# A change to a kernel

A Trainium2 kernel in raw Bass. Each change is traced through the code before it is run; then its result is given, and at the end why.

## The inputs

From the reference program:

~~~python
kernel_name = 'mk_seq_preln_d1_jaxref_r4_6d8ef3'
~~~

The reference program's inputs, by name, type and shape:

~~~text
L0_attn_x: float32 [8, 512, 512]
L0_attn_Wq: float32 [512, 512]
L0_attn_Wk: float32 [128, 512]
L0_attn_Wv: float32 [128, 512]
L0_attn_memory: float32 [128, 128]
L0_attn_memory_norm: float32 [128, 1]
L0_attn_memory_weight: float32 [1]
L0_ffn_router_w: float32 [16, 512]
L0_ffn_e_bias: float32 [16]
L0_ffn_gate_up_proj: float32 [16, 384, 512]
L0_ffn_down_proj: float32 [16, 512, 192]
L0_ffn_shared_gate_w: float32 [192, 512]
L0_ffn_shared_up_w: float32 [192, 512]
L0_ffn_shared_down_w: float32 [512, 192]
~~~

## The kernel

This version passes the check below. Parts that the changes do not touch are left out, as marked.

~~~python
from contextlib import ExitStack
import numpy as np
import concourse.bass as bass
from concourse import mybir
ALU = mybir.AluOpType
ACT = mybir.ActivationFunctionType
F32 = mybir.dt.float32
BF16 = mybir.dt.bfloat16
U32 = mybir.dt.uint32
I32 = mybir.dt.int32
AX_X = mybir.AxisListType.X
P = 128
D = 512
DC = D // P
SEQ = 512
NQ = 4
NH = 8
DH = 16
UT = 256
EPS = 1e-5
E = 16
K = 4
I = 192
# ... lines 24 to 26 left out
RW = 529
CW = D
# ... lines 29 to 34 stand in the diff
    return stride, E * stride
def attention(nc, T, io, shared, keep, scratch):
    x, wq, wk, wv, memory, memory_norm, memory_weight, router_w, e_bias = io
    NU = T // UT
    ctx = ExitStack()
    def sb(name, shape, dt=F32):
        return ctx.enter_context(nc.sbuf_tensor(name, shape, dt))
# ... lines 42 to 49 stand in the diff
    before = sb("before", [P, P], BF16)
    ones = sb("ones", [P, P], BF16)
    gate = sb("gate", [P, 4])
    half = sb("half", [P, 2])
    x_sb = sb("x_sb", [P, 2, 2, D])
    xn = sb("xn", [P, 2, D])
    xnT = sb("xnT", [P, DC, UT])
    stats = sb("stats", [P, 2, 6])
    mv = sb("mv", [P, 2, 2])
    rs = sb("rs", [P, 4, 2])
    qf = sb("qf", [P, NQ + 1, UT])
    rest = sb("rest", [P, NQ + 1, UT])
# ... lines 62 to 68 stand in the diff
    ks = sb("ks", [P, 4, SEQ], BF16)
    vs = sb("vs", [P, 4, 4, 32])
    prob = sb("prob", [P, 4, NQ, SEQ])
    mx = sb("mx", [P, 2, 16])
    mb = sb("mb", [P, 2, 2, 16], BF16)
    mT = sb("mT", [32, 2, P], BF16)
# ... lines 75 to 78 left out
    x2 = sb("x2", [P, 2, D])
# ... lines 80 to 83 left out
    mv2 = sb("mv2", [P, 2, 2])
    rs2 = sb("rs2", [P, 4, 2])
# ... lines 86 to 96 left out
    ps_max = ctx.enter_context(nc.psum_tensor("ps_max", [P, 2, 2, SEQ], F32))
    ps_exp = ctx.enter_context(nc.psum_tensor("ps_exp", [P, 2, SEQ], F32))
    ps_pv = ctx.enter_context(nc.psum_tensor("ps_pv", [P, SEQ], F32))
    ps_misc = ctx.enter_context(nc.psum_tensor("ps_misc", [P, SEQ], F32))
    misc_b = ps_misc[:, :].bitcast(BF16)
    identf, iota16, iotap, ebase, cnt, zero = (keep[k] for k in ("identf", "iota16", "iotap", "ebase", "cnt", "zero"))
    QK, XM, SUM, XN2, XS = (scratch[k] for k in ("QK", "XM", "SUM", "XN2", "XS"))
    X2 = SUM[0][0:T].rearrange("(u t p) d -> u t p d", t=2, p=P)
    s_w = sem("s_weights")
# ... lines 106 to 113 left out
    s_mv = sem("s_mean_var")
    s_rst = sem("s_rstd_steps")
    s_rstd = sem("s_rstd")
    s_xn = sem("s_xn")
    s_xnTp = sem("s_xnT_in_psum")
    s_xnT = sem("s_xnT")
    s_proj = sem("s_proj_in_psum")
    s_qf = sem("s_qkv_in_sbuf")
    s_v = sem("s_v")
    s_eq = sem("s_exp_q")
    s_eq1 = sem("s_exp_q_minus_1")
    s_sig = sem("s_sigma")
# ... lines 126 to 132 stand in the diff
    s_xmst = sem("s_xm_stored")
    s_stage = [sem(f"s_head_staged{k}") for k in range(4)]
# ... lines 135 to 139 left out
    s_mT = sem("s_maxT")
    s_mrow = [sem(f"s_max_rows{k}") for k in range(4)]
# ... lines 142 to 148 left out
    s_o = sem("s_o")
    s_misc = sem("s_misc_free")
# ... lines 151 to 157 left out
    s_mv2 = sem("s_mean_var2")
    s_rst2 = sem("s_rstd2_steps")
    s_rstd2 = sem("s_rstd2")
    s_xn2 = sem("s_xn2")
# ... lines 162 to 176 left out
    ROUTER = 13
    SLOTS = 6
# ... lines 179 to 188 stand in the diff
                with eng.Fori(0, repeats) as r:
# ... lines 190 to 208 stand in the diff
        return lo <= g < hi if isinstance(g, int) else True
    NG = 4 * NB
    block = ctx.enter_context(nc.Block())
    @block.sync
    def _(sp):
        def wait(s, n):
# ... lines 215 to 221 stand in the diff
            sp.dma_start(x_sb[:, bass.ds(a % 2, 1)], rows[:, bass.ds(a, 1), :, :]).then_inc(s_x, 16)
        def stage_head(b, k, g):
            if not (isinstance(g, int) and g < 4):
# ... lines 225 to 227 left out
            src = QK[bass.ds(b, 1), k]
            q = src[:, 0:NQ].rearrange("o q r t -> (o r) q t")
            kk = src[:, NQ].rearrange("o r t -> (o r) t")
            for to, n in ((0, 3), (3, 2), (5, 1)):
# ... lines 232 to 242 stand in the diff
                    wait(s_x2, 2 * c)
                wait(s_xmst, 16 * c + 16)
                sp.dma_start(xm_sb[:], XM[bass.ds(c, 1)].rearrange("o t p d -> (o p) t d")).then_inc(s_xml, 16)
            if a is not None:
                if not (isinstance(a, int) and a == 0):
                    store_xm(a - 1)
# ... lines 249 to 256 stand in the diff
            sp.dma_start(X2[bass.ds(c, 1)].rearrange("o t p d -> (o p) t d"), x2[:]).then_inc(s_x2st, 16)
        def store_xn2(c):
            wait(s_xn2, 2 * c + 2)
# ... lines 260 to 289 stand in the diff
        sp.dma_start(iotap[:], scratch["c_iotap"]).then_inc(s_const, 16)
        sp.dma_start(rest[:, 0, 0:P], scratch["c_before"]).then_inc(s_const, 16)
        sp.dma_start(gate[:, 0:1], memory_weight.partition_broadcast(P)).then_inc(s_const, 16)
# ... lines 293 to 306 stand in the diff
    def _(pool):
        def wait(s, n):
            pool.wait_ge(s, n)
            pool.sem_inc(s_plg, 1)
        def copy(out, in_):
            return pool.tensor_scalar(out, in_, 1.0, 0.0, ALU.mult, ALU.add)
# ... lines 313 to 325 left out
        def rstd(u, mv_, rs_, ready, steps, done):
# ... lines 327 to 331 left out
            wait(steps, 5 * u + 2)
            pool.tensor_tensor(rs_[:, 2, :], rs_[:, 0, :], rs_[:, 1, :], ALU.mult).then_inc(steps, 1)
            wait(steps, 5 * u + 3)
            pool.tensor_tensor(rs_[:, 2, :], rs_[:, 2, :], rs_[:, 1, :], ALU.mult).then_inc(steps, 1)
            wait(steps, 5 * u + 4)
# ... lines 337 to 359 stand in the diff
            if k == 0:
                wait(s_v, 2 * (b // 2) + 2)
            src = v_all[:, bass.ds((b // 2) * 4, 4), bass.ds((b % 2) * 4 * DH + k * DH, DH)]
            pool.tensor_copy(vs[:, k, :, 0:DH], src).then_inc(s_vs, 1)
        def scatter(c):
            wait(s_slot, c + 1)
            wait(s_xn2, 2 * c + 2)
            for t in range(2):
                for j in range(K):
# ... lines 369 to 432 stand in the diff
                               ACT.Copy).then_inc(s_xn2T, 1)
            def exp_logits():
# ... lines 435 to 445 stand in the diff
                    act.wait_ge(s_sc, n + 1)
                    if q == 0 and not (isinstance(g, int) and g < 3):
                        act.wait_ge(s_pv, 4 * g + s - 11)
                    act.activation(prob[:, s, q], ps_exp[:, q % 2], ACT.Exp, scale=SCALE).then_inc(s_exp, 1)
            def oT_out(g):
                act.wait_ge(s_pv, 4 * g - 8)
                if not (isinstance(g, int) and g == 3):
                    act.wait_ge(s_otp, g - 3)
                act.activation(oT[:], ps_pv[:], ACT.Copy).then_inc(s_oT, 1)
            def mT_out(g, k):
                act.wait_ge(s_mTp, g)
                if not (isinstance(g, int) and g < 3):
# ... lines 458 to 478 stand in the diff
        dve.memset(ks[ROWS:ROWS + 32, :, :], 1.0).then_inc(s_cst, 1)
        dve.memset(cnt[:], 0.0).then_inc(s_cst, 1)
        dve.wait_ge(s_gate, 1)
        dve.tensor_scalar(gate[:, 2:3], gate[:, 1:2], 1.0, None, ALU.add).then_inc(s_gate, 1)
# ... lines 483 to 489 left out
        dve.tensor_copy(identb[:], identf[:]).then_inc(s_cst, 1)
        dve.tensor_copy(before[:], rest[:, 0, 0:P]).then_inc(s_cst, 1)
        dve.tensor_scalar(tokf[:, 0:1], iotap[:], 1.0, None, ALU.mult)
        dve.tensor_scalar(tokf[:, 1:2], iotap[:], float(P), None, ALU.add).then_inc(s_tok, 1)
        dve.wait_ge(s_tok, 1)
# ... lines 495 to 543 stand in the diff
                if not (isinstance(c, int) and c == 0):
                    dve.wait_ge(s_x2st, 32 * c)
                for hf in range(2):
                    ring = (2 * (c // 2) + hf) % 8
# ... lines 548 to 554 stand in the diff
                stats_of(c, t, x2[:, t], stats2, mv2, s_bn2, s_mv2)
            def c_norm(t):
# ... lines 557 to 563 stand in the diff
            def router():
                if isinstance(c, int) and c == 0:
                    dve.wait_ge(s_eb, 48)
                dve.wait_ge(s_el, c + 1)
                link(dve.tensor_scalar(rt[:, 2], rt[:, 0], 1.0, None, ALU.add), 1)
                link(dve.reciprocal(rt[:, 1], rt[:, 2]), 2)
                link(dve.tensor_tensor(rt[:, 2], rt[:, 1], eb_sb[:, :].unsqueeze(1).to_broadcast([P, 2, E]), ALU.add), 3)
            def best():
# ... lines 572 to 575 left out
            def chosen():
# ... lines 577 to 589 left out
            def ranks_of():
# ... lines 591 to 594 left out
            def slots():
# ... lines 596 to 598 left out
                link2(dve.tensor_tensor(rk[:, 1], rk[:, 0], ebase[:, :].unsqueeze(1).to_broadcast([P, 2, E]), ALU.add), 4)
                link2(dve.tensor_tensor(mw[:], mk[:], rk[:, 1].unsqueeze(2).to_broadcast([P, 2, K, E]), ALU.mult), 5)
                link2(dve.tensor_reduce(slotf[:], mw[:], AX_X, ALU.add), 6)
                last = isinstance(c, int) and c == NU - 1
                if not (last or isinstance(c, int) and c == 0):
# ... lines 604 to 620 stand in the diff
                if not (isinstance(g, int) and g < 3):
                    dve.wait_ge(s_mTp, g - 2)
                dve.tensor_scalar(mb[:, j, 0], mx[:, j], -1.0, None, ALU.mult).then_inc(s_mh, 1)
                dve.wait_ge(s_mh, g)
                dve.scalar_tensor_tensor(mb[:, j, 1], mx[:, j], -1.0, mb[:, j, 0], ALU.mult, ALU.subtract).then_inc(s_mb, 1)
            def maxima(g, k, s, p):
                dve.wait_ge(s_maxp, 8 * g + 2 * s + p + 1)
                dve.tensor_reduce(mx[:, k % 2, 4 * s + 2 * p:4 * s + 2 * p + 2], ps_max[:, p], AX_X,
                                  ALU.max).then_inc(s_maxd, 1)
            def o_out(g, k):
                v = ps_misc[:, :].rearrange("p (n e) -> p n e", e=32)
                dve.wait_ge(s_otp, g - 2)
                dve.reciprocal(rec[:, :].unsqueeze(2), v[:, :, DH:DH + 1]).then_inc(s_rec, 1)
                dve.wait_ge(s_rec, g - 2)
                kk = (k + 1) % 4
# ... lines 636 to 714 stand in the diff
                set_free(s_xn2T, 2 * c + t + 1)
            def c_logits():
                if isinstance(c, int) and c == 0:
                    pe.wait_ge(s_eb, 48)
                free_misc()
                pe.wait_ge(s_xn2T, 2 * c + 2)
                for t in range(2):
                    for i in range(DC):
                        mm = pe.matmul(ps_misc[:, t * E:(t + 1) * E], xn2T[:, i, t * P:(t + 1) * P], rw_sb[:, i],
# ... lines 724 to 726 left out
            def c_rank():
                free_misc()
                pe.wait_ge(s_mkb, c + 1)
                for to, terms in enumerate((((before, 0),), ((before, 1), (ones, 0)), ((ones, 0), (ones, 1)))):
                    for n, (m, t) in enumerate(terms):
                        mm = pe.matmul(ps_misc[:, to * E:(to + 1) * E], m[:], mkb[:, t], start=(n == 0),
# ... lines 733 to 749 stand in the diff
                if s == 0 and p == 0:
                    pe.wait_ge(s_stage[k], STAGED * (b + 1))
                for i in range(2):
                    st = 2 * p + i
                    mm = pe.matmul(ps_max[:, p, i], qs[0:ROWS, k, s, st * P:(st + 1) * P], ks[0:ROWS, k], start=True,
# ... lines 755 to 767 left out
            def pv(g, kk, t, n):
                pe.wait_ge(s_exp, 4 * n + 4)
                if t == 0:
                    if not (isinstance(g, int) and g == 2):
                        pe.wait_ge(s_oT, g - 2)
                    pe.wait_ge(s_vs, g - 1)
                for q in range(NQ):
                    mm = pe.matmul(ps_pv[32 * q:32 * q + 32, :], vs[:, kk, t], prob[:, t, q], start=(t == 0), stop=(t == 3))
                mm.then_inc(s_pv, 1)
            def max_T(g, k):
                free_misc()
                pe.wait_ge(s_mb, g)
                pe.transpose(misc_b[0:32, 0:P], mb[:, (k + 1) % 2].rearrange("p a n -> p (a n)"), identb[:]).then_inc(s_mTp, 1)
                set_free(s_mT, g)
            def o_T(g):
                free_misc()
                pe.wait_ge(s_oT, g - 2)
                for i in range(4):
# ... lines 786 to 815 stand in the diff
    NT = T // P
# ... lines 817 to 827 left out
    def sb(name, shape, dt=F32):
        return ctx.enter_context(nc.sbuf_tensor(name, shape, dt))
    def sem(name):
        return ctx.enter_context(nc.semaphore(name))
    identf, iota16, iotap, ebase, cnt, zero = (keep[k] for k in ("identf", "iota16", "iotap", "ebase", "cnt", "zero"))
# ... lines 833 to 858 left out
    ps_x = ctx.enter_context(nc.psum_tensor("ps_x", [P, 2, DC, P], F32))
    ps_gu = ctx.enter_context(nc.psum_tensor("ps_gu", [P, 2, D], F32))
    ps_h = ctx.enter_context(nc.psum_tensor("ps_h", [P, DC, P], F32))
    ps_y = ctx.enter_context(nc.psum_tensor("ps_y", [P, 2, D], F32))
# ... lines 863 to 928 left out
        def wait(s, n):
            sp.wait_ge(s, n)
            sp.sem_inc(s_spg, 1)
# ... lines 932 to 971 left out
        first = [Pair(h, 0, h) for h in range(2)]
# ... lines 973 to 982 left out
        def wait(s, n):
            pool.wait_ge(s, n)
            pool.sem_inc(s_plg, 1)
# ... lines 986 to 1021 left out
        def body(before, pair, following, later):
            if before.exists and before.kind == ROUTED:
                add_rows(before)
# ... lines 1025 to 1074 left out
        def body(before, pair, following, later):
            silu(pair)
            if following.exists:
                x_out(following)
            if before.exists and not before.late:
                y_out(before)
            if before.exists and before.kind == SHARED and not before.late:
                store(before)
# ... lines 1083 to 1086 left out
        steps = [0]
# ... lines 1088 to 1253 left out
    NU = T // UT
# ... lines 1255 to 1284 left out
def kept(nc, ctx, T):
    def sb(name, shape, dt=F32):
        return ctx.enter_context(nc.sbuf_tensor(name, shape, dt))
    return {"identf": sb("identf", [P, P]), "iota16": sb("iota16", [P, E]), "iotap": sb("iotap", [P, 1]),
            "ebase": sb("ebase", [P, E]), "cnt": sb("cnt", [P, 1, E]), "zero": sb("zero", [P, RW]),
            "last_rows": sb("last_rows", [P, 2, RW]), "last_slots": sb("last_slots", [P, 2, K], U32),
            "sgu": sb("sgu_sb", [P, DC, 2 * I]), "sdn": sb("sdn_sb", [P, D]), "sdnr": sb("sdnr_sb", [P, D])}
def kernel(L0_attn_x, L0_attn_Wq, L0_attn_Wk, L0_attn_Wv, L0_attn_memory, L0_attn_memory_norm, L0_attn_memory_weight,
# ... lines 1293 to 1300 left out
    B, S, _ = x.shape
# ... lines 1302 to 1329 left out
~~~

## The check

Each version is built for the chip and then run in the instruction-level simulator with its race detector on. The run must end, and the outputs must be finite and agree with the reference within bounds. A version can fail by a data race, a semaphore race, a deadlock, NaN or inf, wrong values, a read of memory that it has not written, or a refusal by the build. The simulator fills memory that was never written with NaN and refuses most reads of bytes that still belong to an earlier tile.

## Change 1, to the kernel above

~~~diff
--- before.py
+++ after.py
@@ -29,6 +29,7 @@
 TOK = D + E
 ROWS = 6 * DH
 MROWS = 2
+MEM = 3
 SCALE = 1.0 / float(np.sqrt(np.float32(DH)))
 def sizes(T):
     stride = T + P
@@ -42,8 +43,7 @@
     def sem(name):
         return ctx.enter_context(nc.semaphore(name))
     w_sb = sb("w_sb", [P, DC, D + 2 * P])
-    mem_sb = sb("mem_sb", [P, P])
-    memn_sb = sb("memn_sb", [P, 1])
+    mem_sb = sb("mem_sb", [P, P + 1])
     rw_sb = sb("rw_sb", [P, DC, E])
     eb_sb = sb("eb_sb", [P, E])
     identb = sb("identb", [P, P], BF16)
@@ -62,7 +62,7 @@
     parts = sb("parts", [P, NQ + 1, PARTS, UT], BF16)
     sg = sb("sg", [P, NQ, UT])
     sig = sb("sig", [P, NQ, UT])
-    rn = sb("rn", [P, 2, 2, NQ])
+    rn = sb("rn", [P, 2, MEM])
     am = sb("am", [P, 2, D])
     v_all = sb("v_all", [P, T // P, P])
     qs = sb("qs", [P, 4, NQ, SEQ], BF16)
@@ -126,7 +126,7 @@
     s_split = sem("s_split_steps")
     s_parts = sem("s_parts")
     s_qk = sem("s_qk_stored")
-    s_den = sem("s_mem_norm_in_psum")
+    s_memw = sem("s_memory_weighted")
     s_rn = sem("s_mem_norm_steps")
     s_amp = sem("s_mem_in_psum")
     s_am = sem("s_mem_read")
@@ -179,10 +179,10 @@
     NB = NU
     PHASES = [(0, None, None, 2), (2, 0, None, 1), (3, 1, None, 2), (5, 3, 0, 1), (6, 4, 1, NU - 7), (NU - 1, NB - 3, NU - 6, 1),
               (None, NB - 2, NU - 5, 1), (None, NB - 1, NU - 4, 1), (None, NB, NU - 3, 1), (None, None, NU - 2, 2)]
-    def phases(eng, body, pair):
+    def phases(eng, body, first, last):
         for a0, b0, c0, repeats in PHASES:
             if b0 is None:
-                pair([[None if i is None else i + n for i in (a0, None, c0)] for n in range(2)])
+                first() if c0 is None else last()
             elif repeats == 1:
                 body(a0, b0, c0)
             else:
@@ -190,19 +190,28 @@
                     body(*(None if i is None else r + i for i in (a0, b0, c0)))
     def heads_of(b):
         return [(k, 4 * b + k) for k in range(4)]
-    MID, END = 0.0, 0.5
-    STAGGER = 6
-    def schedule(a, c, of_a, of_c):
+    PLACES = 32
+    APART_A, APART_C = 20, 10
+    MEM_ROUNDS = [[(0, 0), (0, 1), (0, 2)], [(0, 3), (1, 0), (1, 1)], [(1, 2), (1, 3)]]
+    def schedule(of_a, of_next, of_c):
         def at(place):
-            for of, unit in ((of_a, a), (of_c, c)):
-                for task in of.get(place, []) if unit is not None else []:
+            for table, p in ((of_a, place), (of_next, place - PLACES), (of_c, place)):
+                for task in table.get(p, []):
                     task()
         return at
-    def staggered(ats):
-        for e in range(16 + STAGGER):
-            for place in (MID, END):
-                for n, at in enumerate(ats):
-                    at(e - STAGGER * n + place)
+    def next_of(a):
+        return None if a is None or (isinstance(a, int) and a == NU - 1) else a + 1
+    def ends(tables, apart):
+        for p in range(-PLACES, PLACES + apart * (len(tables) - 1)):
+            for n, table in enumerate(tables):
+                for task in table.get(p - apart * n, []):
+                    task()
+    def early(table):
+        return {p: tasks for p, tasks in table.items() if p < 0}
+    def prologue(of_a):
+        ends([of_a(0), of_a(1), early(of_a(2))], APART_A)
+    def epilogue(of_c):
+        ends([of_c(NU - 2), of_c(NU - 1)], APART_C)
     def xn2_of(c):
         return keep["last_rows"] if isinstance(c, int) and c == NU - 1 else xn2
     def runs(g, lo, hi):
@@ -215,7 +224,7 @@
             sp.wait_ge(s, n)
             sp.sem_inc(s_spg, 1)
         def store_xm(a):
-            wait(s_am, 2 * a + 2)
+            wait(s_am, MEM * a + MEM)
             sp.dma_start(XM[bass.ds(a, 1)].rearrange("o t p d -> (o p) t d"), am[:]).then_inc(s_xmst, 16)
         def load_x(a):
             rows = x.rearrange("(u t p) d -> p u t d", p=P, t=2)
@@ -232,11 +241,6 @@
                 sp.dma_start(qs[to * DH:(to + n) * DH, k], q[0:n * DH]).then_inc(s_stage[k], 16)
             for to, part in enumerate((0, 0, 0, 1, 1, 2)):
                 sp.dma_start(ks[to * DH:(to + 1) * DH, k], kk[part * DH:(part + 1) * DH]).then_inc(s_stage[k], 16)
-        def max_rows(g, k):
-            wait(s_mT, g + 1)
-            for part in range(MROWS):
-                sp.dma_start(qs[ROWS + part:ROWS + part + 1, k].rearrange("p q (s j) -> p (q s) j", j=P),
-                             mT[16 * part:16 * part + 16, k % 2]).then_inc(s_mrow[k], 16)
         def loads(a, b, c):
             if c is not None:
                 if not (isinstance(c, int) and c == 0):
@@ -249,8 +253,9 @@
             elif isinstance(b, int) and b == NB - 2:
                 store_xm(NU - 1)
         def next_x(a):
-            if a is not None and not (isinstance(a, int) and a == NU - 1):
-                wait(s_mv, 2 * a + 2)
+            if next_of(a) is not None:
+                if not (isinstance(a, int) and a == 0):
+                    wait(s_am, MEM * a)
                 load_x(a + 1)
         def store_x2(c):
             wait(s_x2, 2 * c + 2)
@@ -260,30 +265,24 @@
             sp.dma_start(XN2[bass.ds(c, 1)].rearrange("o t p d -> (o p) t d"), xn2_of(c)[:, :, 0:D]).then_inc(s_x2st, 16)
         def body(a, b, c):
             for k, g in heads_of(b):
-                if k == 2:
-                    next_x(a)
-                if k == 1:
-                    loads(a, b, c)
                 if runs(g, 0, NG):
                     stage_head(b, k, g)
-                if runs(g, 2, NG + 2):
-                    max_rows(g - 2, (k + 2) % 4)
-            if c is not None:
+                if k == 0:
+                    loads(a, b, c)
+                if k == 1:
+                    next_x(a)
+                if k == 2 and c is not None:
+                    store_x2(c)
+                    store_xn2(c)
+        def first():
+            next_x(0)
+            next_x(1)
+            store_xm(0)
+        def last():
+            for c in (NU - 2, NU - 1):
+                loads(None, None, c)
                 store_x2(c)
                 store_xn2(c)
-        def pair(units):
-            (a0, _, c0), (a1, _, c1) = units
-            loads(a0, None, c0)
-            if a0 is not None:
-                next_x(a0)
-                loads(a1, None, None)
-                next_x(a1)
-            else:
-                store_x2(c0)
-                loads(None, None, c1)
-                store_xn2(c0)
-                store_x2(c1)
-                store_xn2(c1)
         load_x(0)
         sp.dma_start(identf[:], scratch["c_identf"]).then_inc(s_const, 16)
         sp.dma_start(iota16[:], scratch["c_iota16"]).then_inc(s_const, 16)
@@ -293,14 +292,14 @@
         sp.dma_start(w_sb[:, :, 0:D], wq).then_inc(s_w, 16)
         sp.dma_start(w_sb[:, :, D:D + P], wk).then_inc(s_w, 16)
         sp.dma_start(w_sb[:, :, D + P:], wv).then_inc(s_w, 16)
-        sp.dma_start(mem_sb[:], memory).then_inc(s_w, 16)
-        sp.dma_start(memn_sb[:], memory_norm).then_inc(s_w, 16)
+        sp.dma_start(mem_sb[:, 0:P], memory).then_inc(s_w, 16)
+        sp.dma_start(mem_sb[:, P:P + 1], memory_norm).then_inc(s_w, 16)
         sp.dma_start(rw_sb[:], router_w).then_inc(s_eb, 16)
         sp.dma_start(eb_sb[:], e_bias.partition_broadcast(P)).then_inc(s_eb, 16)
         sp.dma_start(ebase[:], scratch["c_ebase"]).then_inc(s_eb, 16)
         for k in ("sgu", "sdn", "sdnr"):
             sp.dma_start(keep[k][:], shared[k]).then_inc(s_ws, 16)
-        phases(sp, body, pair)
+        phases(sp, body, first, last)
         sp.wait_ge(s_ws, 48)
         sp.wait_ge(s_x2st, 32 * NU)
     @block.gpsimd
@@ -337,23 +336,27 @@
             pool.tensor_scalar(rs_[:, 2, :], rs_[:, 2, :], -0.5, 1.5, ALU.mult, ALU.add).then_inc(steps, 1)
             wait(steps, 5 * u + 5)
             pool.tensor_tensor(rs_[:, 3, :], rs_[:, 1, :], rs_[:, 2, :], ALU.mult).then_inc(done, 1)
-        def split(a):
-            wait(s_qf, 3 * a + 3)
-            if not (isinstance(a, int) and a == 0):
+        def split(a, chunk):
+            wait(s_qf, 3 * a + 2 + chunk)
+            if chunk == 0 and not (isinstance(a, int) and a == 0):
                 wait(s_qk, QK_DMAS * a)
-            copy(parts[:, :, 0], qf[:]).then_inc(s_split, 1)
-            wait(s_split, 3 * a + 1)
-            pool.tensor_tensor(rest[:], qf[:], parts[:, :, 0], ALU.subtract).then_inc(s_split, 1)
-            wait(s_split, 3 * a + 2)
-            copy(parts[:, :, 1], rest[:]).then_inc(s_split, 1)
-            wait(s_split, 3 * a + 3)
-            pool.tensor_tensor(parts[:, :, 2], rest[:], parts[:, :, 1], ALU.subtract).then_inc(s_parts, 1)
+            of = slice(2, NQ + 1) if chunk == 0 else slice(0, 2)
+            copy(parts[:, of, 0], qf[:, of]).then_inc(s_split, 1)
+            wait(s_split, 6 * a + 3 * chunk + 1)
+            pool.tensor_tensor(rest[:, of], qf[:, of], parts[:, of, 0], ALU.subtract).then_inc(s_split, 1)
+            wait(s_split, 6 * a + 3 * chunk + 2)
+            copy(parts[:, of, 1], rest[:, of]).then_inc(s_split, 1)
+            wait(s_split, 6 * a + 3 * chunk + 3)
+            pool.tensor_tensor(parts[:, of, 2], rest[:, of], parts[:, of, 1], ALU.subtract).then_inc(s_parts, 1)
         def store_split(a):
-            wait(s_parts, a + 1)
+            wait(s_parts, 2 * a + 2)
             for h in range(NH):
                 dst = QK[bass.ds(2 * (a // 2) + h // 4, 1), h % 4].rearrange("o q (s d) t -> (o d) (q s) t", d=DH)
                 pool.dma_start(dst[:, :, bass.ds((a % 2) * UT, UT)],
                                parts[h * DH:(h + 1) * DH].rearrange("p q s t -> p (q s) t")).then_inc(s_qk, 16)
+        def elu(a):
+            wait(s_eq, a + 1)
+            pool.tensor_scalar(sg[:], sg[:], 1.0, -1.0, ALU.min, ALU.add).then_inc(s_eq1, 1)
         def stage_v(b, k, g):
             if not (isinstance(g, int) and g < 4):
                 wait(s_pv, 4 * g - 12)
@@ -369,64 +372,62 @@
                     at = slot_now[:, t, j:j + 1]
                     pool.indirect_dma_start(XS, bass.IndirectOffsetOnAxis(ap=at, axis=0), xn2_of(c)[:, t],
                                              None).then_inc(s_sct, 16)
+        def of_a(a):
+            if a is None:
+                return {}
+            return {-10: [lambda: rstd(a, mv, rs, s_mv, s_rst, s_rstd)],
+                    10: [lambda: split(a, 0)], 16: [lambda: split(a, 1), lambda: elu(a), lambda: store_split(a)]}
+        def of_c(c):
+            if c is None:
+                return {}
+            of = {10: [lambda: rstd(c, mv2, rs2, s_mv2, s_rst2, s_rstd2)]}
+            if not (isinstance(c, int) and c == NU - 1):
+                of[31] = [lambda: scatter(c)]
+            return of
         def body(a, b, c):
-            def head_v(k):
-                if b is not None and runs(4 * b + k, 0, NG):
-                    stage_v(b, k, 4 * b + k)
-            head_v(0)
-            head_v(1)
-            if a is not None:
-                rstd(a, mv, rs, s_mv, s_rst, s_rstd)
-            if c is not None:
-                rstd(c, mv2, rs2, s_mv2, s_rst2, s_rstd2)
-            head_v(2)
-            if a is not None:
-                split(a)
-            head_v(3)
-            if a is not None:
-                store_split(a)
-            if c is not None:
-                scatter(c)
-        def pair(units):
-            (a0, _, c0), (a1, _, c1) = units
-            if a0 is not None:
-                for a in (a0, a1):
-                    rstd(a, mv, rs, s_mv, s_rst, s_rstd)
-                for a in (a0, a1):
-                    split(a)
-                    store_split(a)
-            else:
-                for c in (c0, c1):
-                    rstd(c, mv2, rs2, s_mv2, s_rst2, s_rstd2)
-                scatter(c0)
+            at = schedule(of_a(a), of_a(next_of(a)), of_c(c))
+            for k, g in heads_of(b):
+                for p in range(8):
+                    if p == 1 and runs(g, 0, NG):
+                        stage_v(b, k, g)
+                    at(8 * k + p)
         clear_sums()
-        phases(pool, body, pair)
+        phases(pool, body, lambda: prologue(of_a), lambda: epilogue(of_c))
         pool.wait_ge(s_sct, (NU - 1) * 2 * K * 16)
         pool.wait_ge(s_clear, 16 * 3)
     @block.scalar
     def _(act):
         act.wait_ge(s_const, 16 * 5)
         act.activation(gate[:, 1:2], gate[:, 0:1], ACT.Exp, scale=-1.0).then_inc(s_gate, 1)
-        def body(a, b, c):
+        def of_a(a):
+            if a is None:
+                return {}
             def xnT_out(t):
                 act.wait_ge(s_xnTp, 2 * a + t + 1)
                 act.activation(xnT[:, :, t * P:(t + 1) * P], ps_misc[:, :].rearrange("p (c t) -> p c t", c=DC),
                                ACT.Copy).then_inc(s_xnT, 1)
+            def v_out():
+                act.wait_ge(s_proj, 4 * a + 1)
+                act.activation(v_all[:, bass.ds(2 * a, 2)], ps_misc[:, 0:UT].rearrange("p (t f) -> p t f", t=2),
+                               ACT.Copy, scale=gate[:, 3:4]).then_inc(s_v, 1)
             def q_out(j):
-                act.wait_ge(s_proj, 3 * a + j + 1)
-                if j == 0 and not (isinstance(a, int) and a == 0):
-                    act.wait_ge(s_parts, a)
+                act.wait_ge(s_proj, 4 * a + (4, 2)[j])
+                if j == 1 and not (isinstance(a, int) and a == 0):
+                    act.wait_ge(s_parts, 2 * a)
                     act.wait_ge(s_sig, a)
                 act.activation(qf[:, 2 * j:2 * j + 2], ps_misc[:, :].rearrange("p (q t) -> p q t", q=2),
                                ACT.Copy).then_inc(s_qf, 1)
-            def kv_out():
-                act.wait_ge(s_proj, 3 * a + 3)
-                act.activation(v_all[:, bass.ds(2 * a, 2)], ps_misc[:, UT:].rearrange("p (t f) -> p t f", t=2),
-                               ACT.Copy).then_inc(s_v, 1)
+            def k_out():
+                act.wait_ge(s_proj, 4 * a + 3)
                 act.activation(qf[:, NQ], ps_misc[:, 0:UT], ACT.Copy).then_inc(s_qf, 1)
             def exp_q():
                 act.wait_ge(s_qf, 3 * a + 3)
                 act.activation(sg[:], qf[:, 0:NQ], ACT.Exp).then_inc(s_eq, 1)
+            return {-4: [lambda: xnT_out(0)], -2: [lambda: xnT_out(1)], 1: [v_out], 7: [lambda: q_out(1)], 9: [k_out],
+                    15: [lambda: q_out(0)], 16: [exp_q]}
+        def of_c(c):
+            if c is None:
+                return {}
             def xn2T_out(t):
                 act.wait_ge(s_xn2Tp, 2 * c + t + 1)
                 act.activation(xn2T[:, :, t * P:(t + 1) * P], ps_misc[:, :].rearrange("p (c t) -> p c t", c=DC),
@@ -435,11 +436,9 @@
                 act.wait_ge(s_lg, c + 1)
                 act.activation(rt[:, 0], ps_misc[:, 0:2 * E].rearrange("p (t e) -> p t e", t=2), ACT.Exp,
                                scale=-1.0).then_inc(s_el, 1)
-            at = schedule(a, c, {5: [lambda: xnT_out(0)], 6: [lambda: xnT_out(1)], 7 + END: [lambda: q_out(0)],
-                                 8 + END: [lambda: q_out(1)], 9: [kv_out, exp_q]},
-                          {7 + END: [lambda: xn2T_out(0)], 8 + END: [lambda: xn2T_out(1)], 10: [exp_logits]}
-                          if a is None else
-                          {10: [lambda: xn2T_out(0)], 11: [lambda: xn2T_out(1)], 11 + END: [exp_logits]})
+            return {16: [lambda: xn2T_out(0)], 20: [lambda: xn2T_out(1)], 25: [exp_logits]}
+        def body(a, b, c):
+            at = schedule(of_a(a), of_a(next_of(a)), of_c(c))
             def exps(g, s, qs_):
                 for q in qs_:
                     n = 16 * g + 4 * s + q - 32
@@ -458,21 +457,25 @@
                     times = (g - 3) // 4 + 1 if isinstance(g, int) else b + (k == 3)
                     act.wait_ge(s_mrow[(k + 1) % 4], 16 * MROWS * times)
                 act.activation(mT[:, (k + 1) % 2], misc_b[0:32, 0:P], ACT.Copy).then_inc(s_mT, 1)
-            if b is None:
-                return at
+            def max_rows(g, k):
+                act.wait_ge(s_mT, g)
+                for part in range(MROWS):
+                    act.dma_start(qs[ROWS + part:ROWS + part + 1, (k + 3) % 4].rearrange("p q (s j) -> p (q s) j", j=P),
+                                  mT[16 * part:16 * part + 16, (k + 1) % 2]).then_inc(s_mrow[(k + 3) % 4], 16)
             for k, g in heads_of(b):
                 for s in range(4):
-                    if runs(g, 2, NG + 2):
-                        exps(g, s, (0, 1))
-                    at(4 * k + s + MID)
-                    if runs(g, 2, NG + 2):
-                        exps(g, s, (2, 3))
-                    at(4 * k + s + END)
-                    if s == 0 and runs(g, 3, NG + 3):
-                        oT_out(g)
-                    if s == 1 and runs(g, 1, NG + 1):
-                        mT_out(g, k)
-        phases(act, body, lambda units: staggered([body(*unit) for unit in units]))
+                    for half_ in range(2):
+                        p = 2 * s + half_
+                        if runs(g, 2, NG + 2):
+                            exps(g, s, (2 * half_, 2 * half_ + 1))
+                        if p == 0 and runs(g, 3, NG + 3):
+                            oT_out(g)
+                        if p == 4 and runs(g, 1, NG + 1):
+                            max_rows(g, k)
+                        at(8 * k + p)
+                        if p == 3 and runs(g, 1, NG + 1):
+                            mT_out(g, k)
+        phases(act, body, lambda: prologue(of_a), lambda: epilogue(of_c))
     @block.vector
     def _(dve):
         dve.memset(ones[:], 1.0).then_inc(s_cst, 1)
@@ -495,49 +498,51 @@
         dve.wait_ge(s_zero, 1)
         dve.tensor_scalar(zero[:, TOK:TOK + 1].bitcast(U32), iotap[:], float(T), None, ALU.add)
         dve.sem_inc(s_misc, 1)
+        dve.wait_ge(s_w, 16 * 5)
+        dve.tensor_scalar(mem_sb[:, 0:P], mem_sb[:, 0:P], gate[:, 1:2], None, ALU.mult).then_inc(s_memw, 1)
         def gated(s, n):
             dve.wait_ge(s, n)
             dve.sem_inc(s_dvg, 1)
-        def body(a, b, c):
-            def stats_of(u, t, src, st, mv_, bn, done):
-                dve.bn_stats(st[:, t], src).then_inc(bn, 1)
-                gated(bn, 2 * u + t + 1)
-                dve.bn_aggr(mv_[:, t], st[:, t]).then_inc(done, 1)
-            def normalise(u, t, src, out, mv_, rs_, ready, done):
-                dve.wait_ge(ready, u + 1)
-                dve.tensor_scalar(out[:, t, 0:D], src, mv_[:, t, 0:1], rs_[:, 3, t:t + 1], ALU.subtract,
-                                  ALU.mult).then_inc(done, 1)
+        def stats_of(u, t, src, st, mv_, bn, done):
+            dve.bn_stats(st[:, t], src).then_inc(bn, 1)
+            gated(bn, 2 * u + t + 1)
+            dve.bn_aggr(mv_[:, t], st[:, t]).then_inc(done, 1)
+        def of_a(a):
+            if a is None:
+                return {}
             def x_of(t):
                 return x_sb[:, bass.ds(a % 2, 1), t].rearrange("p o d -> p (o d)")
             def a_stats(t):
                 gated(s_x, 16 * a + 16)
                 stats_of(a, t, x_of(t), stats, mv, s_bn, s_mv)
             def a_norm(t):
+                dve.wait_ge(s_rstd, a + 1)
                 if not (isinstance(a, int) and a == 0):
                     dve.wait_ge(s_xnTp, 2 * a)
-                normalise(a, t, x_of(t), xn, mv, rs, s_rstd, s_xn)
-            def a_elu(step):
-                if step == 0:
-                    dve.wait_ge(s_eq, a + 1)
-                    dve.tensor_scalar(sg[:], sg[:], 1.0, -1.0, ALU.min, ALU.add).then_inc(s_eq1, 1)
-                else:
-                    dve.wait_ge(s_eq1, a + 1)
-                    dve.tensor_tensor(sig[:], qf[:, 0:NQ], sg[:], ALU.max).then_inc(s_sig, 1)
-            def mem_norm():
-                dve.wait_ge(s_den, a + 1)
-                dve.reciprocal(rn[:, 0], ps_misc[:, 0:2 * NQ].rearrange("p (t q) -> p t q", t=2)).then_inc(s_rn, 1)
-                dve.wait_ge(s_rn, 2 * a + 1)
-                dve.tensor_scalar(rn[:, 1], rn[:, 0], gate[:, 1:2], None, ALU.mult).then_inc(s_rn, 1)
-            def mem_out(t):
-                dve.wait_ge(s_rn, 2 * a + 2)
-                dve.wait_ge(s_amp, 2 * a + t + 1)
-                if t == 0 and not (isinstance(a, int) and a == 0):
+                dve.tensor_scalar(xn[:, t], x_of(t), mv[:, t, 0:1], rs[:, 3, t:t + 1], ALU.subtract, ALU.mult).then_inc(s_xn, 1)
+            def elu():
+                dve.wait_ge(s_eq1, a + 1)
+                if not (isinstance(a, int) and a == 0):
+                    dve.wait_ge(s_amp, MEM * a)
+                dve.tensor_tensor(sig[:], qf[:, 0:NQ], sg[:], ALU.max).then_inc(s_sig, 1)
+            def mem_out(n):
+                pieces = MEM_ROUNDS[n]
+                dve.wait_ge(s_amp, MEM * a + n + 1)
+                sums_ = ps_misc[:, 0:len(pieces) * (P + 1)].rearrange("p (i f) -> p i f", f=P + 1)
+                dve.reciprocal(rn[:, n % 2, 0:len(pieces)].unsqueeze(2), sums_[:, :, P:P + 1]).then_inc(s_rn, 1)
+                dve.wait_ge(s_rn, MEM * a + n + 1)
+                if n == 0 and not (isinstance(a, int) and a == 0):
                     dve.wait_ge(s_xmst, 16 * a)
-                for q in range(NQ):
+                for i, (t, q) in enumerate(pieces):
                     f = slice(q * P, (q + 1) * P)
-                    last = dve.scalar_tensor_tensor(am[:, t, f], ps_misc[:, f], rn[:, 1, t, q:q + 1], x_of(t)[:, f],
+                    last = dve.scalar_tensor_tensor(am[:, t, f], sums_[:, i, 0:P], rn[:, n % 2, i:i + 1], x_of(t)[:, f],
                                                     ALU.mult, ALU.add)
                 last.then_inc(s_am, 1)
+            return {-16: [lambda: a_stats(0)], -14: [lambda: a_stats(1)], -7: [lambda: a_norm(0)], -6: [lambda: a_norm(1)], 20: [elu], 21: [lambda: mem_out(0)], 23: [lambda: mem_out(1)],
+                    31: [lambda: mem_out(2)]}
+        def of_c(c):
+            if c is None:
+                return {}
             def c_residual(t):
                 dve.wait_ge(s_xml, 16 * c + 16)
                 dve.wait_ge(s_o, 8 * (c // 2) + 8)
@@ -548,7 +553,7 @@
                     o = o_all[:, bass.ds(ring, 1), bass.ds((2 * (c % 2) + t) * NQ, NQ)].rearrange("p r q h d -> p (r q) (h d)")
                     x4 = x2[:, t].rearrange("p (q v f) -> p q v f", q=NQ, v=2)[:, :, hf]
                     m4 = xm_sb[:, t].rearrange("p (q v f) -> p q v f", q=NQ, v=2)[:, :, hf]
-                    last = dve.scalar_tensor_tensor(x4, o, gate[:, 3:4], m4, ALU.mult, ALU.add)
+                    last = dve.tensor_tensor(x4, o, m4, ALU.add)
                 last.then_inc(s_x2, 1)
             def c_stats(t):
                 gated(s_x2, 2 * c + t + 1)
@@ -557,7 +562,9 @@
                 if not (isinstance(c, int) and c in (0, NU - 1)):
                     dve.wait_ge(s_sct, 2 * K * 16 * c)
                     dve.wait_ge(s_xn2Tp, 2 * c)
-                normalise(c, t, x2[:, t], xn2_of(c), mv2, rs2, s_rstd2, s_xn2)
+                dve.wait_ge(s_rstd2, c + 1)
+                dve.tensor_scalar(xn2_of(c)[:, t, 0:D], x2[:, t], mv2[:, t, 0:1], rs2[:, 3, t:t + 1], ALU.subtract,
+                                  ALU.mult).then_inc(s_xn2, 1)
             def link(ins, n):
                 ins.then_inc(s_rt, 1)
                 gated(s_rt, ROUTER * c + n)
@@ -604,17 +611,11 @@
                     dve.wait_ge(s_sct, 2 * K * 16 * c)
                 dve.tensor_scalar(xn2_of(c)[:, :, TOK:TOK + 1].bitcast(U32), tokf[:, :].unsqueeze(2), -float(UT), None, ALU.add)
                 dve.tensor_copy((keep["last_slots"] if last else slot_now)[:], slotf[:]).then_inc(s_slot, 1)
-            at = schedule(a, c, {0: [lambda: a_stats(0)], 1: [lambda: a_stats(1)], 4: [lambda: a_norm(0)],
-                                 4 + END: [lambda: a_norm(1)], 9 + END: [lambda: a_elu(0)], 10: [lambda: a_elu(1)],
-                                 12: [mem_norm], 12 + END: [lambda: mem_out(0)], 15 + END: [lambda: mem_out(1)]},
-                          {1: [lambda: c_residual(0)], 1 + END: [lambda: c_residual(1)], 3: [lambda: c_stats(0)],
-                           3 + END: [lambda: c_stats(1)], 5: [lambda: c_norm(0)], 5 + END: [lambda: c_norm(1)],
-                           10 + END: [router], 11: [best], 11 + END: [chosen], 12 + END: [ranks_of], 13: [weights],
-                           13 + END: [slots]}
-                          if a is None else
-                          {7: [lambda: c_residual(0)], 7 + END: [lambda: c_residual(1)], 8: [lambda: c_stats(0)],
-                           8 + END: [lambda: c_stats(1)], 9: [lambda: c_norm(0), lambda: c_norm(1)],
-                           11 + END: [router], 12: [best], 12 + END: [chosen], 13: [ranks_of], 13 + END: [weights], 14 + END: [slots]})
+            return {6: [lambda: c_residual(0)], 7: [lambda: c_residual(1)], 8: [lambda: c_stats(0)], 9: [lambda: c_stats(1)],
+                    13: [lambda: c_norm(0)], 14: [lambda: c_norm(1)], 26: [router], 27: [best], 28: [chosen],
+                    29: [ranks_of], 30: [weights], 31: [slots]}
+        def body(a, b, c):
+            at = schedule(of_a(a), of_a(next_of(a)), of_c(c))
             def split_max(g, k):
                 dve.wait_ge(s_maxd, 8 * g)
                 j = (k + 1) % 2
@@ -636,79 +637,84 @@
                 bb = b if k == 3 else b - 1
                 dve.tensor_tensor(o_all[:, bass.ds(bb % 8, 1), :, kk].rearrange("p r n d -> p (r n) d"), v[:, :, 0:DH],
                                   rec[:, :].unsqueeze(2).to_broadcast([P, 16, DH]), ALU.mult).then_inc(s_o, 1)
-            if b is None:
-                return at
             for k, g in heads_of(b):
                 for s in range(4):
-                    if s == 0 and runs(g, 1, NG + 1):
-                        split_max(g, k)
-                    if runs(g, 0, NG):
-                        maxima(g, k, s, 0)
-                    at(4 * k + s + MID)
-                    if runs(g, 0, NG):
-                        maxima(g, k, s, 1)
-                    if s == 2 and runs(g, 3, NG + 3):
-                        o_out(g, k)
-                    at(4 * k + s + END)
-        phases(dve, body, lambda units: staggered([body(*unit) for unit in units]))
+                    for half_ in range(2):
+                        p = 2 * s + half_
+                        if p == 0 and runs(g, 1, NG + 1):
+                            split_max(g, k)
+                        if runs(g, 0, NG):
+                            maxima(g, k, s, half_)
+                        if p == 2 and runs(g, 3, NG + 3):
+                            o_out(g, k)
+                        at(8 * k + p)
+        phases(dve, body, lambda: prologue(of_a), lambda: epilogue(of_c))
     @block.tensor
     def _(pe):
         pe.wait_ge(s_const, 16 * 5)
         pe.wait_ge(s_cst, 5)
         last_use = []
-        def body(a, b, c):
-            def free_misc():
-                for s, n in last_use:
-                    pe.wait_ge(s, n)
-            def set_free(s, n):
-                last_use[:] = [(s, n)]
-            def transposes(src, t, ready, n, done):
-                pe.wait_ge(ready, n)
-                for i in range(DC):
-                    mm = pe.transpose(ps_misc[:, i * P:(i + 1) * P], src[:, t, i * P:(i + 1) * P], identf[:])
-                mm.then_inc(done, 1)
+        def free_misc():
+            for s, n in last_use:
+                pe.wait_ge(s, n)
+        def set_free(s, n):
+            last_use[:] = [(s, n)]
+        def transposes(src, t, ready, n, done):
+            pe.wait_ge(ready, n)
+            for i in range(DC):
+                mm = pe.transpose(ps_misc[:, i * P:(i + 1) * P], src[:, t, i * P:(i + 1) * P], identf[:])
+            mm.then_inc(done, 1)
+        def of_a(a):
+            if a is None:
+                return {}
             def a_T(t):
                 free_misc()
                 transposes(xn, t, s_xn, 2 * a + t + 1, s_xnTp)
                 set_free(s_xnT, 2 * a + t + 1)
-            def a_q(j):
-                if isinstance(a, int) and a == 0 and j == 0:
+            def a_v():
+                free_misc()
+                if isinstance(a, int) and a == 0:
                     pe.wait_ge(s_w, 16 * 5)
-                free_misc()
                 pe.wait_ge(s_xnT, 2 * a + 2)
-                for q in range(2):
+                for t in range(2):
+                    for i in range(DC):
+                        mm = pe.matmul(ps_misc[:, t * P:(t + 1) * P], xnT[:, i, t * P:(t + 1) * P],
+                                       w_sb[:, i, D + P:D + 2 * P], start=(i == 0), stop=(i == DC - 1))
+                mm.then_inc(s_proj, 1)
+                set_free(s_v, a + 1)
+            def a_q(j, part):
+                steps = [(q, i) for q in range(2) for i in range(DC)]
+                if part == 0:
+                    free_misc()
+                for q, i in steps[(0, 3, 6)[part]:(3, 6, 8)[part]]:
                     o = (2 * j + q) * P
-                    for i in range(DC):
-                        mm = pe.matmul(ps_misc[:, q * UT:(q + 1) * UT], w_sb[:, i, o:o + P], xnT[:, i], start=(i == 0),
-                                       stop=(i == DC - 1))
-                mm.then_inc(s_proj, 1)
-                set_free(s_qf, 3 * a + j + 1)
-            def a_kv():
+                    mm = pe.matmul(ps_misc[:, q * UT:(q + 1) * UT], w_sb[:, i, o:o + P], xnT[:, i], start=(i == 0),
+                                   stop=(i == DC - 1))
+                if part == 2:
+                    mm.then_inc(s_proj, 1)
+                    set_free(s_qf, 3 * a + (3, 1)[j])
+            def a_k():
                 free_misc()
                 for i in range(DC):
-                    pe.matmul(ps_misc[:, 0:UT], w_sb[:, i, D:D + P], xnT[:, i], start=(i == 0), stop=(i == DC - 1))
-                for t in range(2):
-                    for i in range(DC):
-                        mm = pe.matmul(ps_misc[:, UT + t * P:UT + (t + 1) * P], xnT[:, i, t * P:(t + 1) * P],
-                                       w_sb[:, i, D + P:D + 2 * P], start=(i == 0), stop=(i == DC - 1))
+                    mm = pe.matmul(ps_misc[:, 0:UT], w_sb[:, i, D:D + P], xnT[:, i], start=(i == 0), stop=(i == DC - 1))
                 mm.then_inc(s_proj, 1)
-                set_free(s_qf, 3 * a + 3)
-            def a_den():
+                set_free(s_qf, 3 * a + 2)
+            def a_mem(n):
                 free_misc()
+                if isinstance(a, int) and a == 0 and n == 0:
+                    pe.wait_ge(s_memw, 1)
                 pe.wait_ge(s_sig, a + 1)
-                for t in range(2):
-                    for q in range(NQ):
-                        mm = pe.matmul(ps_misc[:, t * NQ + q:t * NQ + q + 1], sig[:, q, t * P:(t + 1) * P], memn_sb[:],
-                                       start=True, stop=True)
-                mm.then_inc(s_den, 1)
-                set_free(s_rn, 2 * a + 1)
-            def a_mem(t):
-                free_misc()
-                for q in range(NQ):
-                    mm = pe.matmul(ps_misc[:, q * P:(q + 1) * P], sig[:, q, t * P:(t + 1) * P], mem_sb[:], start=True,
-                                   stop=True)
+                for i, (t, q) in enumerate(MEM_ROUNDS[n]):
+                    mm = pe.matmul(ps_misc[:, i * (P + 1):(i + 1) * (P + 1)], sig[:, q, t * P:(t + 1) * P], mem_sb[:],
+                                   start=True, stop=True)
                 mm.then_inc(s_amp, 1)
-                set_free(s_am, 2 * a + t + 1)
+                set_free(s_am, MEM * a + n + 1)
+            return {-4: [lambda: a_T(0)], -2: [lambda: a_T(1)], 1: [a_v], 5: [lambda: a_q(1, 0)], 6: [lambda: a_q(1, 1)],
+                    7: [lambda: a_q(1, 2)], 9: [a_k], 13: [lambda: a_q(0, 0)], 14: [lambda: a_q(0, 1)], 15: [lambda: a_q(0, 2)],
+                    21: [lambda: a_mem(0)], 23: [lambda: a_mem(1)], 31: [lambda: a_mem(2)]}
+        def of_c(c):
+            if c is None:
+                return {}
             def c_T(t):
                 free_misc()
                 transposes(xn2_of(c), t, s_xn2, 2 * c + t + 1, s_xn2Tp)
@@ -733,17 +739,11 @@
                                        stop=(n == len(terms) - 1))
                 mm.then_inc(s_rkp, 1)
                 set_free(s_misc, c + 2)
-            if b is None and (a == 1 or c == NU - 1):
-                pass
-            elif a is not None:
-                last_use[:] = [] if isinstance(a, int) and a == 0 else [(s_am, 2 * a)]
-            else:
-                last_use[:] = [(s_am, 2 * NU), (s_misc, c + 1)] + ([(s_o, 4 * b - 3)] if b is not None else [])
-            at = schedule(a, c, {5: [lambda: a_T(0)], 6: [lambda: a_T(1)], 7 + END: [lambda: a_q(0)], 8 + END: [lambda: a_q(1)],
-                                 9: [a_kv], 12: [a_den], 12 + END: [lambda: a_mem(0)], 15 + END: [lambda: a_mem(1)]},
-                          {7 + END: [lambda: c_T(0)], 8 + END: [lambda: c_T(1)], 10: [c_logits], 12 + END: [c_rank]}
-                          if a is None else
-                          {10: [lambda: c_T(0)], 11: [lambda: c_T(1)], 11 + END: [c_logits], 13: [c_rank]})
+            return {16: [lambda: c_T(0)], 20: [lambda: c_T(1)], 25: [c_logits], 29: [c_rank]}
+        def body(a, b, c):
+            last_use[:] = ([(s_xnT, 2 * a + 2)] if a is not None else [(s_am, MEM * NU)]) + (
+                [(s_am, MEM * a)] if a is not None else []) + ([(s_misc, c + 1)] if c is not None else [])
+            at = schedule(of_a(a), of_a(next_of(a)), of_c(c))
             def scores_for_max(g, k, s, p):
                 if not (isinstance(g, int) and 8 * g + 2 * s + p < 2):
                     pe.wait_ge(s_maxd, 8 * g + 2 * s + p - 1)
@@ -786,30 +786,31 @@
                     mm = pe.transpose(ps_misc[:, i * P:(i + 1) * P], oT[:, i * P:(i + 1) * P], identf[:])
                 mm.then_inc(s_otp, 1)
                 set_free(s_o, g - 2)
-            if b is None:
-                return at
             for k, g in heads_of(b):
                 for s in range(4):
                     for half_ in range(2):
+                        p = 2 * s + half_
                         if runs(g, 2, NG + 2):
                             scores(g, k, s, (2 * half_,))
                         if runs(g, 0, NG):
                             scores_for_max(g, k, s, half_)
                         if runs(g, 2, NG + 2):
                             scores(g, k, s, (2 * half_ + 1,))
-                        if half_ == 0:
-                            at(4 * k + s + MID)
-                            if s == 0:
-                                if runs(g, 3, NG + 3):
-                                    pv(g - 1, (k + 1) % 4, 3, 4 * g - 9)
-                            elif runs(g, 2, NG + 2):
-                                pv(g, (k + 2) % 4, s - 1, 4 * g - 8 + s - 1)
-                    at(4 * k + s + END)
-                    if s == 1 and runs(g, 1, NG + 1):
-                        max_T(g, k)
-                    if s == 2 and runs(g, 3, NG + 3):
-                        o_T(g)
-        phases(pe, body, lambda units: staggered([body(*unit) for unit in units]))
+                        if p == 0 and runs(g, 3, NG + 3):
+                            for t in (2, 3):
+                                pv(g - 1, (k + 1) % 4, t, 4 * g - 12 + t)
+                        if p == 4 and runs(g, 2, NG + 2):
+                            for t in (0, 1):
+                                pv(g, (k + 2) % 4, t, 4 * g - 8 + t)
+                        at(8 * k + p)
+                        if p == 2 and runs(g, 3, NG + 3):
+                            o_T(g)
+                        if p == 3 and runs(g, 1, NG + 1):
+                            max_T(g, k)
+        def last():
+            last_use[:] = [(s_misc, NU - 1)]
+            epilogue(of_c)
+        phases(pe, body, lambda: prologue(of_a), last)
     ctx.close()
 def feed_forward(nc, T, io, keep, scratch, out):
     wts_w, dnr_w = io
~~~

### Trace

1. Hunks in order.
 - Constants: `MEM = 3`. `mem_sb` becomes [P, 129] and absorbs `memn_sb`. `rn` becomes [P, 2, 3].
 - Semaphores: `s_den` is replaced by `s_memw`.
 - `phases` takes `first` and `last`. `schedule`, `ends`, `prologue` and `epilogue` replace the staggered pair, with 32 places and spacings of 20 and 10.
 - SP: `store_xm` waits on three rounds. `next_x` now waits on `s_am` instead of `s_mv`. `max_rows` leaves SP, and loads and stores are reordered.
 - Pool: `split` in two chunks, `elu`, `rstd` and `scatter` at places.
 - ACT: projection copies are reordered, v is scaled by `gate[:, 3:4]`, and `max_rows` DMAs arrive.
 - DVE: memory is pre-scaled by `gate[:, 1:2]`, with three `mem_out` rounds, and the residual becomes a plain add.
 - PE: `a_v`, `a_q` in parts, `a_k`, `a_mem` over 129 columns, and pv in pairs.

2. Memory operand. `mem_sb[:, 0:P]` and `mem_sb[:, P:P + 1]` are filled by two DMAs. Together with the three weight DMAs they bring `s_w` to 80, the value in `dve.wait_ge(s_w, 16 * 5)`. DVE scales columns 0 to 127 only, so column 128 stays the plain norm. PE waits `s_memw` 1 before unit 0's first round. A round writes at most 3 * 129 = 387 fp32 columns, 1548 bytes, inside the 2048-byte bank. Sums divide by column 128 after the scale, which is the old product. Lines 483 to 489, which finish `gate`, are left out.

3. Gate on ACT. `v_out` reads `gate[:, 3:4]` with no `s_gate` wait. Is it ordered? It waits `s_proj`; PE got there through `s_xn`, which DVE increments in `a_norm`, later on the DVE queue than the setup. The Trainium skill's PSUM page calls the VectorE queue strict FIFO. The write of column 3 is in the unseen lines, so no finding rests on it.

4. Split chunks. Chunk 0 touches indices 2 to 4 and waits `s_qf` 3a+2, reached after `q_out(1)` and `k_out`. Chunk 1 touches 0 and 1 at 3a+3. `s_split` gains 3 per chunk, so the waits 6a+1, 2, 3 and 6a+4, 5, 6 match. Overwriting `qf` for unit a starts with `q_out(1)`, which waits `s_parts` 2a and `s_sig` a. That closes the reuse of `qf`, `rest` and `sg`.

5. `ps_misc` held across `a_q` parts. In a body the parts sit at 5, 6, 7 and 13, 14, 15. Other users are `a_v` at 1, `a_k` at 9, `o_T` after 2, 10, 18, 26, `max_T` after 3, 11, 19, 27, c tasks at 16, 20, 25, 29, next-unit transposes at 28 and 30, and memory at 21, 23, 31. None falls within either group. In the prologue, unit 1's parts are at p 25 to 27 and 33 to 35; unit 0 has PE tasks at 21, 23, 31 and unit 2 at 36, 38. The held bank is safe.

6. pv pairs. At head g, p = 0, PE runs t = 2, 3 of group g-3 with waits `s_exp` 4(4g-12+t)+4, met by exps of head g-1. ACT's reuse wait `s_pv` 4g+s-11 asks at s = 0, 1 for pv issued at p 4 of head g-1, and at s = 2, 3 for pv at p 0 of head g. Both precede on PE. `oT_out(g)` gives `s_oT` g-2 before t = 0 at p 4. No cycle here.

7. x buffer in a steady body. `x_sb` has two slots, unit u in slot u % 2. For a = 6, SP at k = 1 runs `wait(s_am, MEM * a)` = 18, then loads unit 7 into slot 1. Units 0 to 5 have given 18 increments once the previous body's place 31 is past. DVE asks for unit 7 at place 32 - 16 = 16. Unit 5, the slot's last reader, is finished, so this holds without a cycle.

8. x buffer in the prologue. Does the same wait fit `ends([of_a(0), of_a(1), early(of_a(2))], APART_A)`? A task of table n with key K is issued at p = K + 20n. On DVE:
 - unit 0: stats at -16, -14; norms at -7, -6; elu 20; `mem_out(0)` 21; `mem_out(1)` 23; `mem_out(2)` 31.
 - unit 1: stats at 4, 6; norms 13, 14; elu 40; memory 41, 43, 51.
 - unit 2, early: stats at -16 + 40 = 24 and 26; norms 33, 34.
 So `a_stats(0)` of unit 2 is issued at p 24, ahead of unit 0's `mem_out(2)` at p 31 on the same queue.

9. What unit 2's stats wait for: `gated(s_x, 16 * a + 16)` = 48. Increments of `s_x`: the opening `load_x(0)` gives 16, and `next_x(0)` skips its wait and gives 32. `next_x(1)` has `next_of(1)` = 2 and a != 0, so it runs `wait(s_am, MEM * a)` = 3 before `load_x(2)`, the only source of the step to 48.

10. What `s_am` can hold by then. Each `mem_out` ends in one `last.then_inc(s_am, 1)`. Before p 24 on DVE only rounds 0 and 1 of unit 0 were issued, so `s_am` is 2. The third increment stands behind the blocked wait. Could another engine raise `s_am`, or another SP line load unit 2? The printed lines put `s_am` increments in `mem_out` only. `first()` is SP's whole prologue, and later bodies start at `next_x(2)`. Neither opens the loop. DVE waits for SP's DMA, and SP waits for DVE.

11. Spread of the stall. PE finishes what it can, but unit 0's `a_mem(2)` does not raise `s_am`. Unit 1's elu at p 40 never runs on DVE, so unit 1's memory rounds do not either. ACT stops at unit 2's transposes, whose `xn` is never made. The old wait was `s_mv` on the stats only, which did not reach past later DVE work.

12. Rest, briefly. `max_rows` on ACT waits `s_mT` g, raised by its own earlier `mT_out`, a completion wait before a DMA read. The epilogue order of c tasks lies after the stall. The unseen gate ordering is a possible concern only. The cycle of steps 8 to 10 depends on no timing, holds at the first prologue, and comes before any output is written. The forecast is a hang with DVE at `s_x` 48 and SP at `s_am` 3.

Verdict before the run: it deadlocks (chance of passing: 3 in 100).

### Result

The version deadlocked.

~~~text
DeadlockException: Deadlock detected!
simulate(): machine quiescent with 42 timeline(s) still parked — deadlock:
  core 0 I-2045: parked on SemWait { wait: SyncWait { sync_type: semaphore, id: 115, ant_name: Some("s_proj_in_psum"), wait_mode: sem_ge_imm, wait_value: Some(8), wait_reg: None }, receive_overhead_ns: 8 }
  core 0 I-3986: parked on SemWait { wait: SyncWait { sync_type: semaphore, id: 107, ant_name: Some("s_x_loaded"), wait_mode: sem_ge_imm, wait_value: Some(48), wait_reg: None }, receive_overhead_ns: 11 }
  core 0 I-6230: parked on SemWait { wait: SyncWait { sync_type: semaphore, id: 127, ant_name: Some("s_mem_read"), wait_mode: sem_ge_imm, wait_value: Some(3), wait_reg: None }, receive_overhead_ns: 29 }
[cut]
~~~

## Trying a fix

Steps 8 to 10 found it: I-3986 waits `s_x_loaded` 48, I-6230 `s_mem_read` 3; the message is cut. Unit 2's stats must follow unit 0's `mem_out(2)`. Also, `next_x(0)` lost its `s_mv` wait.

~~~diff
--- before.py
+++ after.py
@@ -210,5 +210,5 @@
         return {p: tasks for p, tasks in table.items() if p < 0}
     def prologue(of_a):
-        ends([of_a(0), of_a(1), early(of_a(2))], APART_A)
+        ends([of_a(0), of_a(1), {p + 8: tasks for p, tasks in early(of_a(2)).items()}], APART_A)
     def epilogue(of_c):
         ends([of_c(NU - 2), of_c(NU - 1)], APART_C)
@@ -255,5 +255,7 @@
         def next_x(a):
             if next_of(a) is not None:
-                if not (isinstance(a, int) and a == 0):
+                if isinstance(a, int) and a == 0:
+                    wait(s_mv, 2)
+                else:
                     wait(s_am, MEM * a)
                 load_x(a + 1)
~~~

Unit 2's stats move to places 32 and 34, after `mem_out(2)` at 31, so `s_am` reaches 3 before DVE asks for `s_x` 48. Its transposes fall at 44 and 46, outside the held groups 25 to 27 and 33 to 35. The `s_mv` 2 wait needs only the first load. The remaining risk is a hidden fault in the steady bodies or the epilogue, which the first run never reached; this keeps the odds moderate. Chance of passing: 77 in 100.

The patched version passed the check.

The run confirms that the patched version ends with right values and no reported race; it was not run on a chip. Shifting unit 2's early tasks by 8 puts DVE's wait for `s_x` 48 behind unit 0's `mem_out(2)`, which removes the cycle. The `s_mv` wait gives up the unguarded second load, and no run tested that hunk alone. A third `x_sb` slot with a matching wait would be another place, if space allows.

## Why change 1 failed

The rule is that a wait is never met when its increment stands behind another blocked wait on the same in-order queue, and that wait needs the first one met. The order comes from the code's places, and the Trainium skill's PSUM page calls VectorE's queue strict FIFO. Before the change `next_x` waited only for `s_mv`. The skill's page on debugging hangs lists unsatisfiable semaphore waits, so a chip would hang too (not run).

The trace in hindsight. The forecast was right, and steps 8 to 10 decided it.

Step 11 is false where it says "ACT stops at unit 2's transposes". ACT parks earlier, at `q_out(0)` of unit 1, waiting for `s_proj` 4 * 1 + 4 = 8. PE stops at place 33 in `free_misc()` for `s_am` 3, ahead of unit 2's transposes at 36 and 38. I-6230 can be this wait or SP's, since both ask for 3 and the message names no engine; the code shows that both park.

Step 9 notes that `next_x(0)` skips its wait. The printed part of the failing run's message names no race.

Steps 2 and 3 left the ordering of `gate` open because those lines are left out. The patched version, which leaves the gate's lines as they were, ran without a reported race.

To carry over. When a software pipeline's prologue interleaves units by a fixed spacing, and a buffer reload waits on an older unit's last step, compute the issue place of that step and of the newer unit's first wait for the reload; where both stand on the same in-order queue, the older step must come first.
